# A change to a kernel

A Trainium2 kernel in raw Bass. Each change is traced through the code before it is run; then its result is given, and at the end why.

## The inputs

The reference program's inputs, by name, type and shape:

~~~text
x: float32 [4, 2048, 512]
ctx_1024: float32 [4, 154, 512]
itok_BxS_0_511: int32 [4, 2048]
L0_xattn_Wq: float32 [512, 512]
L0_xattn_Wkv: float32 [1024, 512]
L0_xattn_Wo: float32 [512, 512]
L0_ffn_w_gate: float32 [1536, 512]
L0_ffn_w_up: float32 [1536, 512]
L0_ffn_w_down: float32 [512, 1536]
~~~

## The kernel

This version passes the check below. Parts that the changes do not touch are left out, as marked.

~~~python
import itertools
from contextlib import ExitStack
import concourse.bass as bass
from concourse import mybir
F32 = mybir.dt.float32
F16 = mybir.dt.float16
# ... lines 7 to 12 stand in the diff
PEAK = bass.bass_isa.ReduceOp.max
P = 128
D = 512
DC = D // P
H, HD = 16, 32
W = 4
F = 1536
FC = F // P
QB = 32
BLK = 512
# ... lines 23 to 28 left out
KVSCALE = 2.0 ** -14
LOW = -3.0e38
UN = 4
UNITS = FC // UN
UE = UN * BLK
READY = 30
KEPT = 8
def need(eng, sem, value):
    if isinstance(value, int) and value <= 0:
        return
    eng.wait_ge(sem, value)
class Scope:
# ... lines 41 to 54 left out
    def sem(self, name):
        self.own.append(self.nc.alloc_semaphore(f"{self.tag}_{name}"))
        return self.own[-1]
    def sems(self, names):
        return {n: self.sem(n) for n in names.split()}
def chain(eng, sem):
    count = [0]
    def link(ins):
        count[0] += 1
        ins.then_inc(sem, 1)
        eng.wait_ge(sem, count[0])
    return link
def prepare(nc, keep, x, ctx_t, wkv_t, idx_t, wq_t, wo_t, gate_n, table, B, LKV):
    T = x.shape[0]
    NT = T // P
# ... lines 70 to 78 left out
    al = keep["alpha"]
# ... lines 80 to 85 left out
    with Scope(nc, "pr") as s:
# ... lines 87 to 105 left out
        names = "ctx wkv wq wo ids"
        loaded = {n: s.sem(f"{n}_in") for n in names.split()}
        gate_in = [s.sem(f"gate_in{i}") for i in range(2)]
        x_in = [s.sem(f"x_in{i}") for i in range(XB)]
# ... lines 110 to 115 left out
        def flat(t):
            return t.rearrange("p a b -> p (a b)")
        with nc.Block() as block:
            @block.sync
            def _(sp):
                sp.dma_start(fc[:, :], ctx_t).then_inc(loaded["ctx"], 16)
                sp.dma_start(fk[:, :], wkv_t).then_inc(loaded["wkv"], 16)
                sp.dma_start(fq[:, :], wq_t).then_inc(loaded["wq"], 16)
                sp.dma_start(fo[:, :], wo_t).then_inc(loaded["wo"], 16)
                sp.dma_start(ids[:, :], idx_t).then_inc(loaded["ids"], 16)
# ... lines 126 to 136 left out
            def _(dve):
# ... lines 138 to 146 left out
                dve.wait_ge(loaded["ctx"], 16)
                matrix_peak(pk1[:, 1:2], fc[:, :])
                dve.wait_ge(loaded["wkv"], 16)
                matrix_peak(pk1[:, 0:1], fk[:, :]).then_inc(m["peaks1"], 1)
                dve.wait_ge(loaded["wq"], 16)
                matrix_peak(pk2[:, 0:1], fq[:, :])
                dve.wait_ge(m["all1"], 1)
                link(nc.vector.tensor_scalar(al[:, 2:4], all1[:, :], 1e-30, 1.0 / SPAN, ALU.max, ALU.mult))
                nc.vector.reciprocal(unit1[:, :], al[:, 2:4]).then_inc(m["units1"], 1)
                dve.wait_ge(m["units1"], 1)
                nc.vector.tensor_scalar(flat(kw[0][:]), fk[:, :], unit1[:, 0:1], None, ALU.mult).then_inc(m["k_hi"], 1)
                dve.wait_ge(m["c_hi"], 1)
                nc.vector.scalar_tensor_tensor(out=flat(cx[1][:]), in0=fc[:, :], scalar=unit1[:, 1:2], in1=flat(cx[0][:]),
                                               op0=ALU.mult, op1=ALU.subtract).then_inc(m["c_lo"], 1)
                dve.wait_ge(m["k_hi"], 1)
                nc.vector.scalar_tensor_tensor(out=flat(kw[1][:]), in0=fk[:, :], scalar=unit1[:, 0:1], in1=flat(kw[0][:]),
                                               op0=ALU.mult, op1=ALU.subtract).then_inc(m["k_lo"], 1)
                dve.wait_ge(loaded["wo"], 16)
# ... lines 165 to 174 left out
                link(nc.vector.tensor_scalar(al[:, 0:2], all2[:, 0:2], 1e-30, 1.0 / SPAN, ALU.max, ALU.mult))
                link(nc.vector.tensor_scalar(al[:, 4:5], all2[:, 2:3], WMAX / SPAN, None, ALU.mult))
                nc.vector.reciprocal(unit2[:, 0:2], al[:, 0:2])
                nc.vector.reciprocal(unit2[:, 2:3], al[:, 4:5]).then_inc(m["units2"], 1)
# ... lines 179 to 186 left out
                dve.wait_ge(loaded["ids"], 16)
# ... lines 188 to 193 left out
                for i, (n, f) in enumerate((("wq", fq), ("wo", fo))):
                    hi, lo = keep[n]
                    nc.vector.tensor_scalar(flat(hi[:]), f[:, :], unit2[:, i:i + 1], None, ALU.mult).then_inc(m["q_hi"], 1)
                    dve.wait_ge(m["q_hi"], i + 1)
                    nc.vector.scalar_tensor_tensor(out=flat(lo[:]), in0=f[:, :], scalar=unit2[:, i:i + 1], in1=flat(hi[:]),
                                                   op0=ALU.mult, op1=ALU.subtract).then_inc(m["q_lo"], 1)
                    statistics(6)
                link(nc.vector.tensor_tensor(al[:, 8:9], al[:, 2:3], al[:, 3:4], ALU.mult))
                link(nc.vector.tensor_scalar(al[:, 9:10], al[:, 8:9], al[:, 0:1], float(HD) ** -0.5 / KVSCALE, ALU.mult, ALU.mult))
                link(nc.vector.tensor_scalar(al[:, 10:11], al[:, 8:9], al[:, 1:2], 1.0 / KVSCALE, ALU.mult, ALU.mult))
# ... lines 204 to 222 left out
            def _(act):
                todo = iter(enumerate(act_tiles))
                def moments(count):
                    for k, t in itertools.islice(todo, count):
# ... lines 227 to 229 left out
                        nc.scalar.activation(passed[:, 0, :], row, ACT.Identity, scale=1.0 / D,
# ... lines 231 to 233 left out
                        nc.scalar.activation(passed[:, 1, :], row, ACT.Square, scale=-1.0, bias=mv[:, t, 0:1],
                                             accum_out=mv[:, t, 1:2]).then_inc(m["moment"], 1)
                act.wait_ge(m["units1"], 1)
                nc.scalar.activation(flat(cx[0][:]), fc[:, :], ACT.Copy, scale=unit1[:, 1:2]).then_inc(m["c_hi"], 1)
                for n in range(NG):
                    i, half = n // 2, n % 2
                    act.wait_ge(m["kv_ready"], n + 1)
                    nc.scalar.activation(kv[0:rows_of(i), i, half * D:(half + 1) * D], pk[n % 4][0:rows_of(i), :], ACT.Copy,
                                         scale=KVSCALE).then_inc(m["kv_out"], 1)
# ... lines 243 to 269 left out
                nc.scalar.activation(y0[:, :], lnv[:, :], ACT.Exp, scale=-0.5).then_inc(m["ln"], 1)
# ... lines 271 to 296 left out
            def _(pe):
                def product(n, a, w, first=False, last=False):
                    i, half = n // 2, n % 2
                    for c in range(DC):
                        mm = nc.tensor.matmul(pk[n % 4][0:rows_of(i), :], cx[a][:, c, i * P:i * P + rows_of(i)],
                                              kw[w][:, c, half * D:(half + 1) * D],
                                              start=first and c == 0, stop=last and c == DC - 1)
                    return mm
# ... lines 305 to 320 left out
                for g in range(24):
# ... lines 322 to 325 left out
                    for c in range(4):
                        at = r * D + c * P
                        mm = nc.tensor.transpose(pt[g % 4][:, c * P:(c + 1) * P], src[:, at:at + P], keep["ident16"][:, :])
                    mm.then_inc(m["turned"], 1)
def attention(nc, keep, x, table, x1_d, hT_d, B):
    T = x.shape[0]
    NT = T // P
    NP = NT // 2
    KR, XR = 6, 8
    with Scope(nc, "at") as s:
# ... lines 336 to 340 left out
        raw, sc, ds, ex, pr = (s.sb(n, [P, 2, W, H], F32) for n in ("raw", "sc", "ds", "ex", "pr"))
# ... lines 342 to 351 left out
        x_in = [s.sem(f"x_in{i}") for i in range(XR)]
        x1_out = [s.sem(f"x1_out{i}") for i in range(XR)]
        hT_out = [s.sem(f"hT_out{i}") for i in range(2)]
        rows_in = [s.sem(f"rows_in{i}") for i in range(KR)]
        m = s.sems("xn xT xhi xrest xlo q prod raw sc top ds ex tot inv pr pv last half att aT ahi arest alo o x1 "
                   "nmean ssq sqe root rstd norm hn hT hT_sb peak consts reduced")
        wq, wo, ident = keep["wq"], keep["wo"], keep["ident32"]
# ... lines 359 to 361 left out
        slots = range(-3, NP + 6)
# ... lines 363 to 368 left out
        with nc.Block() as block:
            @block.sync
            def _(sp):
                for s_ in slots:
# ... lines 373 to 392 left out
            def _(act):
                def take_xn(t):
# ... lines 395 to 397 left out
                    nc.scalar.activation(xn[:, t % 2, :], xs[:, 2 * (p % XR) + t % 2, :], ACT.Identity,
                                         bias=keep["shift"][:, t:t + 1], scale=keep["rstd"][:, t:t + 1]).then_inc(m["xn"], 1)
# ... lines 400 to 413 left out
                def moments(t):
# ... lines 415 to 418 left out
                    nc.scalar.activation(passed[:, 0, :], row, ACT.Identity, scale=-1.0 / D,
# ... lines 420 to 424 left out
                def normalise(t):
# ... lines 426 to 428 left out
                    nc.scalar.activation(hn[:, t % 2, :], xs[:, 2 * (p % XR) + t % 2, :], ACT.Identity,
                                         bias=shift[:, k:k + 1], scale=rstd[:, k:k + 1]).then_inc(m["hn"], 1)
# ... lines 431 to 437 left out
                for s_ in slots:
# ... lines 439 to 475 left out
            def _(dve):
# ... lines 477 to 479 left out
                def product(t):
# ... lines 481 to 483 left out
                    nc.vector.tensor_tensor(keys, keys, psQ[t % 2][:, :].unsqueeze(1).to_broadcast([P, W, D]),
                                            ALU.mult).then_inc(m["prod"], 1)
                def scores(t):
                    dve.wait_ge(m["prod"], t + 1)
                    nc.vector.tensor_reduce(raw[:, t % 2], kv[:, t % KR, :, 0:D].rearrange("p w (h e) -> p w h e", h=H),
                                            AX.X, ALU.add).then_inc(m["raw"], 1)
# ... lines 490 to 498 left out
                for s_ in slots:
# ... lines 500 to 505 left out
                    if pair(s_):
                        scores(a)
                        scores(a + 1)
                        dve.wait_ge(m["raw"], a + 2)
                        nc.vector.scalar_tensor_tensor(
                            out=sc[:, :, :, :].rearrange("p a w h -> p (a w) h"), in0=raw[:, :, :, :].rearrange("p a w h -> p (a w) h"),
# ... lines 512 to 542 left out
            def _(pool):
# ... lines 544 to 579 left out
                for s_ in slots:
# ... lines 581 to 589 left out
            def _(pe):
                def project(out, hi, lo, w, slot):
                    todo = [(a, b, c) for c in range(DC) for a, b in ((hi, 0), (hi, 1), (lo, 0))]
                    for q, (a, b, c) in enumerate(todo):
                        mm = nc.tensor.matmul(out[:, :], a[:, slot, c, :], w[b][:, c, :],
                                              start=(q == 0), stop=(q == len(todo) - 1))
                    return mm
                def turn(out, a):
                    for c in range(DC):
                        mm = nc.tensor.matmul(out[:, c, :], a[:, c * P:(c + 1) * P], ident[:, :], is_transpose=True,
                                              start=(c == 0), stop=(c == DC - 1))
                    return mm
# ... lines 602 to 611 left out
                def query(t):
                    pe.wait_ge(m["xlo"], t + 1)
                    need(pe, m["prod"], t - 1)
                    project(psQ[t % 2], xhi, xlo, wq, t % 2).then_inc(m["q"], 1)
# ... lines 616 to 630 left out
                for s_ in slots:
# ... lines 632 to 665 left out
def quantiser(nc, link, scale, inv, peak, unit):
    link(nc.vector.tensor_scalar(scale, peak, unit, 1.0 / QMAX, ALU.mult, ALU.mult))
    link(nc.vector.tensor_scalar(scale, scale, TINY, None, ALU.max))
    link(nc.vector.reciprocal(inv, scale))
    link(nc.vector.tensor_tensor(inv, inv, unit, ALU.mult))
def feed(nc, keep, hT_d, hq_d, gate_d, up_d, gate_q, x1_d, out, NB, scale_d, mats):
    g, al_ = keep["g"], keep["alpha"]
    PAIRS = FC // 2
    NU = NB * UNITS
    HALF = FC * D // 2
    NBL = FC * D // QB
    HB = NBL // 2
    PIECES = 4
    PW = FC * D // PIECES
    LANE, STEP = 3, 18
    GR, QR, AR = 4, 4, 9
# ... lines 682 to 690 stand in the diff
    x1_v = x1_d.rearrange("(b n) p d -> b p n d", n=SUB)
    ready = [("kept", v) for v in (KEPT - 1, KEPT - 2, KEPT - 3)]
    here = [("kept", v) for v in range(KEPT - 3)] + [("ring", v) for v in range(KEPT + LOADED, READY)]
    there = [("load", v) for v in range(KEPT, KEPT + LOADED)]
    for a, b in itertools.zip_longest(here, there):
        ready += [e for e in (a, b) if e]
    waiting = list(range(AGAIN, AWAY))
    order, made, home = [], [], []
    for i in range(NU):
        late = made.count("late")
        if len(waiting) * (i + 1) // NU > len(waiting) * i // NU:
            order.append(waiting[late])
            made.append("late")
            home.append("load")
        else:
            where, v = ready[i - late]
            order.append(AWAY + v if v < KEPT else v - KEPT)
            home.append(where)
            made.append("done" if v in DONE else "dve" if made.count("act") > 2 * made.count("dve") else "act")
    def nth(i):
        return made[:i].count(made[i])
    def at_home(i):
# ... lines 713 to 718 stand in the diff
        ab, hq = s.sb("ab", [P, 2, UE], I16), s.sb("hq", [P, 2, DC * BLK], I16)
        t_h = s.sb("h_parts", [P, 2, 2, SUB, DC, P], F16)
        ah, al = t_h[:, 0], t_h[:, 1]
        raw = s.sb("raw", [P, UNITS, UE], F32)
        red, allm, unit = (s.sb(n, [P, 1], F32) for n in ("red_w", "all_w", "unit_w"))
        pp = [s.ps(f"pp{i}", [P, 2, BLK]) for i in range(4)]
        def flat(t):
            names = " ".join(f"a{i}" for i in range(len(t.shape) - 1))
            return t.rearrange(f"p {names} -> p ({names})") if len(t.shape) > 2 else t
        def shorts(t):
            return flat(t).bitcast(I16).rearrange("p (r d) -> p r d", d=UE)
        def floats(t):
            return flat(t).bitcast(F32).rearrange("p (r d) -> p r d", d=UE)
        gin_f = flat(t_gin[:, :, :])
        hb = [floats(ab[:, :, :])[:, 0, :], t_gin[:, GR - 1, :]]
        nat = gin_f[:, 0:2 * HALF].rearrange("p (h d) -> p h d", h=2)
        sig_f = flat(t_sig[:, :, :])
        wp, rp, sp_ = (t.rearrange("p (h d) -> p h d", h=2)
                       for t in (flat(t_ring[:, :, :]).bitcast(F32)[:, 0:2 * PW], sig_f[:, 0:2 * PW], sig_f[:, 2 * PW:4 * PW]))
        q16 = t_ring[:, QR - 1, 0:PW]
        sq_f = t_sq[:, :].bitcast(F32)
        peak, sc, rs, su = (sq_f[:, i * NBL:(i + 1) * NBL] for i in range(4))
        gin, ring, sig, sq = t_gin, t_ring, t_sig[:, 0:2], t_sq
        more = shorts(t_sig[:, :, :])[:, 4:6, :]
        neg = t_sq[:, :].bitcast(I16)
# ... lines 744 to 750 stand in the diff
                  for n in ("gate_all", "up_all"))
        fo_ui, fo_gp = raw, t_gin[:, 2:4, :]
        fo_uq, fo_gq = more, ring[:, 0:2, :]
        fo_o = hq[:, :, :].rearrange("p a d -> p (a d)").bitcast(F32)
        fo_oq = ring[:, 2, :]
        xb = flat(t_h[:, :, :, :, :, :]).bitcast(F32).rearrange("p (b n d) -> p b n d", b=2, n=SUB)
        h_in, hq_out = [s.sem(f"h_in{i}") for i in range(2)], [s.sem(f"hq_out{i}") for i in range(2)]
        hq_in = [s.sem(f"hq_in{i}") for i in range(2)]
        stored = [s.sem(f"stored{i}") for i in range(UNITS)]
        nat_in, piece_in = [s.sem(f"nat_in{i}") for i in range(2)], [s.sem(f"piece_in{i}") for i in range(2)]
# ... lines 761 to 767 stand in the diff
                   "hq ah al mm out peak w_peak w_red w_all w_scales w_sent w_q w_real w_hi w_lo "
                   "gq_act gq_dve ab sig sq gpeak g2 mag gp neg ga_late ga_act ga_dve ua prod "
                   "fsig fsq fgp fgq fuq fo foq foh fol fmm y")
        hpk, hpk_v, hpk_p = whole_peak(nc, s, m, "h", keep["h_peak"][:, :])
        gpk, gpk_v, gpk_p = whole_peak(nc, s, m, "g", keep["gate_peak"][:, :])
        ppk, ppk_v, ppk_p = whole_peak(nc, s, m, "p", keep["gated_peak"][:, :])
        upk, upk_v, upk_p = whole_peak(nc, s, m, "u", keep["up_peak"][:, :])
        opk, opk_v, opk_p = whole_peak(nc, s, m, "o", keep["o_peak"][:, :])
        def kept_w(i, part, j):
            t = keep[mats[i][2]][part]
            return t.rearrange("p a b -> p (a b)")[:, j * PW:(j + 1) * PW]
        def lane(n):
            i, k = (n - LANE) // STEP, (n - LANE) % STEP
            return (i, k) if 0 <= i < 2 else (None, None)
        def first_units(n):
            return [u for u in range(NU) if 2 * (u // 3) + (u % 3 == 2) == n]
# ... lines 784 to 791 stand in the diff
            return ring[:, u % QR, :] if u < AWAY else kept(u - AWAY)
        def again(v):
            if v < KEPT:
                return kept(v)
            r = (v - KEPT) % AR
            return wide[:, r, :] if r < 2 * GR else ring[:, 0, :]
        def stored_first(r):
            return len(range(r, AWAY, QR))
        def have_gq(eng, u):
            if u % 3 == 0:
                eng.wait_ge(m["gq_act"], u // 3 + 1)
            else:
                eng.wait_ge(m["gq_dve"], u - u // 3)
        def gq_free(eng, u):
            if QR <= u < AWAY:
                eng.wait_ge(gq_out[u % QR], 16 * (u // QR))
                eng.wait_ge(m["sig"], u - QR + 1)
        def sig_free(eng, k):
            if k < NU + 2:
                need(eng, m["gpeak"], k - 1)
            else:
                eng.wait_ge(m["sq"], k - 1)
        def sq_free(eng, k):
            if k <= NU:
                need(eng, m["gpeak"], k)
            elif k <= NU + READY:
                eng.wait_ge(m["g2"], k - NU)
            else:
                x = k - NU - READY
# ... lines 821 to 837 stand in the diff
                if u >= AWAY:
                    eng.wait_ge(kept_out[u - AWAY], 16)
                else:
                    eng.wait_ge(again_out[u % AR], 16 * (u // AR + 1))
        def have_magnitude(eng, i):
            if made[i] == "done":
                u = order[i]
                eng.wait_ge(m["mag"], DONE.index(u - AWAY if u >= AWAY else u + KEPT) + 1)
# ... lines 846 to 853 stand in the diff
            if late(n):
                eng.wait_ge(m["fgp"], n - AGAIN + 1)
            else:
                eng.wait_ge(m["fo"], n + 1)
        with nc.Block() as block:
            @block.sync
            def _(sp):
                def load_h(b):
                    if b < NB:
                        need(sp, m["hq"], b - 1)
# ... lines 864 to 868 left out
                def load_piece(i, j):
# ... lines 870 to 873 left out
                    for v, dst in enumerate((rp, sp_)):
# ... lines 875 to 878 left out
                def load_hq(b):
                    if b < NB:
                        sp.wait_ge(m["al"], NB + b - 1)
                        if b < 2:
                            sp.wait_ge(hq_out[b], 16 * (NB // 2))
                        sp.dma_start(hq[:, b % 2, :], hq_d[b]).then_inc(hq_in[b % 2], 16)
                def load_gate(u):
                    if u < NU:
                        if u < GR:
                            sp.wait_ge(m["w_lo"], 2 * PIECES)
                            sp.wait_ge(m["hq"], NB)
                            sp.wait_ge(stored[u % UNITS], 16 * (u // UNITS + 1))
                        else:
                            have_gq(sp, u - GR)
                            sp.wait_ge(m["ab"], u - GR + 1)
                            sp.wait_ge(stored[u % UNITS], 16 * (u // UNITS + 1))
                        sp.dma_start(gin[:, u % GR, :], gate_d[u // UNITS, u % UNITS]).then_inc(gate_in[u % GR], 16)
                def load_again(w):
                    if w < AGAIN:
                        if w < AR:
                            sp.wait_ge(m["sig"], NU)
                            sp.wait_ge(m["ab"], NU)
                            for r in range(QR):
                                sp.wait_ge(gq_out[r], 16 * stored_first(r))
# ... lines 903 to 933 stand in the diff
                            sp.wait_ge(again_out[n % AR], 16 * (n // AR + 1))
                        sp.dma_start(wide[:, n % FG, :], gate_q[n]).then_inc(fg_in[n % FG], 16)
                def load_last_up(n):
                    if n < NU:
# ... lines 938 to 944 stand in the diff
                        if b < 2:
                            sp.wait_ge(m["prod"], NU)
                        else:
                            sp.wait_ge(y_out[b % 2], 16 * (b // 2))
                        sp.dma_start(xb[:, b % 2], x1_v[b]).then_inc(x_in[b % 2], 16)
                load_h(0)
                load_h(1)
                load_natural(0)
                for n in range(NU):
                    b, q = n // UNITS, n % UNITS
                    i, k = lane(n)
                    if i is not None:
                        if k == 3:
                            sp.wait_ge(m["w_scales"], i + 1)
                            for v, t in enumerate((rs, su)):
# ... lines 960 to 971 left out
                load_hq(0)
                for u in range(GR):
                    load_gate(u)
                for n in range(NU):
                    if n % UNITS == 0:
                        load_hq(n // UNITS + 1)
                    for u in first_units(n):
                        load_gate(u + GR)
                    if n >= SECOND:
# ... lines 981 to 991 stand in the diff
                for n in range(-3, NU + UNITS):
                    load_last_gated(n + 6)
                    load_last_up(n + 6)
                    if n == -2:
                        load_x(0)
                        load_x(1)
                    if n >= UNITS and n % UNITS == UNITS - 1:
                        load_x(n // UNITS + 1)
            @block.gpsimd
            def _(pool):
                def store_h(b):
                    pool.wait_ge(m["hq"], b + 1)
                    pool.dma_start(hq_d[b], hq[:, b % 2, :]).then_inc(hq_out[b % 2], 16)
                def store_raw(n):
                    pool.wait_ge(m["peak"], n + 1)
                    to, n = (gate_d, n) if n < NU else (up_d, n - NU)
                    pool.dma_start(to[n // UNITS, n % UNITS], raw[:, n % UNITS, :]).then_inc(stored[n % UNITS], 16)
                def store_gate(u):
                    if u < AWAY:
                        have_gq(pool, u)
                        pool.dma_start(gate_q[u], integers(u)).then_inc(gq_out[u % QR], 16)
                def store_gated(v):
                    pool.wait_ge(m["g2"], v + 1)
                    if v < KEPT:
                        pool.dma_start(gate_q[AWAY + v], again(v)).then_inc(kept_out[v], 16)
                    else:
                        pool.dma_start(gate_q[v - KEPT], again(v)).then_inc(again_out[(v - KEPT) % AR], 16)
                hpk_p(pool)
                store_h(0)
                for n in range(NU):
                    b, q = n // UNITS, n % UNITS
                    store_raw(n)
                    if q == 0 and b + 1 < NB:
# ... lines 1025 to 1029 left out
                gpk_p(pool)
                for n in range(NU):
                    if n == SECOND:
                        ppk_p(pool)
                    for u in first_units(n):
                        store_gate(u)
                    if n >= 1:
                        store_raw(NU + n - 1)
                    for v in second_units(n - 1):
                        store_gated(v)
# ... lines 1040 to 1046 stand in the diff
                        pool.wait_ge(m["y"], (b + 1) * SUB)
                        pool.dma_start(out_v[b], xb[:, b % 2]).then_inc(y_out[b % 2], 16)
                    else:
                        for t in range(SUB):
                            pool.wait_ge(m["y"], b * SUB + t + 1)
                            pool.dma_start(out_v[b][:, t, :], xb[:, b % 2, t, :]).then_inc(y_out[b % 2], 16)
                pool.wait_ge(y_out[(NB - 1) % 2], 16 * ((NB + 1) // 2 - 1 + SUB) if NB % 2 else 16 * (NB // 2 - 1 + SUB))
                pool.wait_ge(y_out[NB % 2], 16 * (NB // 2))
            @block.vector
            def _(dve):
                link = chain(dve, m["dve"])
                def split(b):
                    if b < NB:
                        dve.wait_ge(m["hq"], b + 1)
                    else:
                        dve.wait_ge(hq_in[b % 2], 16 * ((b - NB) // 2 + 1))
                    need(dve, m["mm"], (b - 1) * PAIRS)
                    hi, lo = (t[:, b % 2].rearrange("p n c t -> p (n c t)") for t in (ah, al))
                    nc.vector.tensor_copy(hi, hq[:, b % 2, :]).then_inc(m["ah"], 1)
                    dve.wait_ge(m["ah"], b + 1)
                    nc.vector.tensor_tensor(lo, hq[:, b % 2, :], hi, ALU.subtract).then_inc(m["al"], 1)
                def raw_peak(n):
                    dve.wait_ge(m["out"], 2 * n + 2)
                    to, k = ("gate_peak", n) if n < NU else ("up_peak", n - NU)
                    nc.vector.tensor_reduce(keep[to][:, k:k + 1], raw[:, n % UNITS, :], AX.X, ALU.max,
# ... lines 1072 to 1083 left out
                def weight_unit(i):
# ... lines 1085 to 1087 left out
                    link(nc.vector.reciprocal(unit[:, :], al_[:, a:a + 1]))
                    nc.vector.tensor_scalar(su, sc, unit[:, 0:1], None, ALU.mult).then_inc(m["w_scales"], 1)
# ... lines 1090 to 1105 left out
                for n in range(NU):
                    b, q = n // UNITS, n % UNITS
                    if q == 0 and b + 1 < NB:
                        split(b + 1)
                    if n == NU - 2:
                        split(NB)
# ... lines 1112 to 1134 left out
                def gate_integers(u):
                    if 0 <= u < NU and u % 3:
                        dve.wait_ge(gate_in[u % GR], 16 * (u // GR + 1))
                        gq_free(dve, u)
                        if u >= AWAY:
                            dve.wait_ge(m["mm"], NB * PAIRS)
                        nc.vector.tensor_scalar(integers(u), gin[:, u % GR, :], g[:, 5:6], None, ALU.mult).then_inc(m["gq_dve"], 1)
                def sigmoid_integer(k, a):
                    dve.wait_ge(m["sig"], k + 1)
                    sq_free(dve, k)
                    nc.vector.tensor_scalar(sq[:, :], sig[:, a, :], 65536.0, 65535.0, ALU.mult, ALU.min).then_inc(m["sq"], 1)
                    dve.wait_ge(m["sq"], k + 1)
                def first(u):
                    sigmoid_integer(u, u % 2)
                    gate_integers(u + 2)
                    dve.wait_ge(m["ab"], u + 1)
                    nc.vector.tensor_tensor_reduce(out=sig[:, u % 2, :], in0=ab[:, u % 2, :], in1=sq[:, :], scale=1.0,
                                                   scalar=0.0, op0=ALU.mult, op1=ALU.max,
                                                   accum_out=keep["gated_peak"][:, u:u + 1]).then_inc(m["gpeak"], 1)
                def second(v):
                    sigmoid_integer(NU + v, v % 2)
                    nc.vector.scalar_tensor_tensor(out=again(v), in0=sq[:, :], scalar=g[:, 7:8], in1=again(v),
                                                   op0=ALU.mult, op1=ALU.mult).then_inc(m["g2"], 1)
                gate_integers(1)
                for n in range(NU):
                    if n % UNITS == 1 and n // UNITS + 1 < NB:
                        split(NB + n // UNITS + 1)
                    for u in first_units(n):
                        first(u)
                    if n == SECOND - 1:
                        dve.wait_ge(m["gpeak"], NU)
                        ppk_v(dve)
                    if n == SECOND:
# ... lines 1168 to 1180 left out
                def last_product(n):
                    dve.wait_ge(m["fuq"], n + 1)
                    if n == 0:
                        dve.wait_ge(m["ga_late"], NU - READY)
                    need(dve, m["foq"], n)
                    if late(n):
                        dve.wait_ge(m["fgq"], n - AGAIN + 1)
# ... lines 1188 to 1192 left out
                for i in range(-2, NU):
                    k = i + 2
                    if k < NU and made[k] == "late":
                        x = nth(k)
                        sigmoid_integer(NU + READY + x, 0)
                        need(dve, m["ga_late"], x)
                        if x == 0:
                            dve.wait_ge(m["mm"], 2 * NB * PAIRS)
                        nc.vector.tensor_tensor(late_gp, gated(k), sq[:, :], ALU.mult).then_inc(m["gp"], 1)
                    k = i + 1
                    if 0 <= k < NU and made[k] == "dve":
                        x = nth(k)
                        have_gated(dve, k)
                        need(dve, m["ga_dve"], x)
                        dve.wait_ge(m["gp"], made[:k + 2].count("late"))
                        nc.vector.tensor_scalar(neg[:, :], gated(k), -1.0, None, ALU.mult).then_inc(m["neg"], 1)
                        dve.wait_ge(m["neg"], x + 1)
                        nc.vector.tensor_tensor(gated(k), gated(k), neg[:, :], ALU.max).then_inc(m["ga_dve"], 1)
                    if i >= 0:
                        dve.wait_ge(m["ua"], i + 1)
# ... lines 1213 to 1220 stand in the diff
                opk_v(dve)
                last_product(0)
                dve.wait_ge(m["o_all"], 1)
                quantiser(nc, link, g[:, 12:13], g[:, 13:14], opk[:, :], g[:, 11:12])
                nc.vector.tensor_tensor(g[:, 14:15], g[:, 12:13], al_[:, 6:7], ALU.mult).then_inc(m["o_scales"], 1)
                dve.wait_ge(m["o_scales"], 1)
                def sum_out(b, t):
                    k = b * SUB + t
                    dve.wait_ge(m["fmm"], k + 1)
# ... lines 1230 to 1236 left out
                for n in range(-3, NU + UNITS):
                    k = n + 5
                    if late(k):
                        x = k - AGAIN
                        dve.wait_ge(m["fsig"], x + 1)
                        need(dve, m["fgp"], x)
                        nc.vector.tensor_scalar(sq[:, :], sig[:, x % 2, :], 65536.0, 65535.0, ALU.mult, ALU.min).then_inc(m["fsq"], 1)
# ... lines 1244 to 1263 left out
            def _(act):
                def quantise(b):
                    act.wait_ge(h_in[b % 2], 16 * (b // 2 + 1))
                    need(act, m["al"], b - 1)
                    need(act, hq_out[b % 2], 16 * (b // 2))
                    nc.scalar.activation(hq[:, b % 2, :], hb[b % 2], ACT.Copy,
                                         scale=g[:, 1:2]).then_inc(m["hq"], 1)
                def evict(n, h):
                    act.wait_ge(m["mm"], 2 * n + h + 1)
                    if h == 0:
                        need(act, stored[n % UNITS], 16 * (n // UNITS))
                    nc.scalar.activation(raw[:, n % UNITS, h * 2 * BLK:(h + 1) * 2 * BLK],
# ... lines 1276 to 1278 left out
                for n in range(NU):
# ... lines 1280 to 1285 left out
                    if q == 0 and b + 1 < NB:
# ... lines 1287 to 1289 left out
                def first(u):
                    act.wait_ge(gate_in[u % GR], 16 * (u // GR + 1))
                    if u % 3 == 0:
                        gq_free(act, u)
                        if u >= AWAY:
                            act.wait_ge(m["mm"], NB * PAIRS)
                        nc.scalar.activation(integers(u), gin[:, u % GR, :], ACT.Copy, scale=g[:, 5:6]).then_inc(m["gq_act"], 1)
                    need(act, m["gpeak"], u - 1)
                    nc.scalar.activation(ab[:, u % 2, :], gin[:, u % GR, :], ACT.Abs, scale=g[:, 5:6]).then_inc(m["ab"], 1)
                    have_gq(act, u)
                    nc.scalar.activation(sig[:, u % 2, :], integers(u), ACT.Sigmoid, scale=g[:, 4:5]).then_inc(m["sig"], 1)
                def second(v):
                    k = NU + v
                    if v >= KEPT:
                        w = v - KEPT
                        act.wait_ge(again_in[w % AR], 16 * (w // AR + 1))
                    sig_free(act, k)
                    nc.scalar.activation(sig[:, k % 2, :], again(v), ACT.Sigmoid, scale=g[:, 4:5]).then_inc(m["sig"], 1)
                def magnitude(v):
                    if v < KEPT:
                        act.wait_ge(kept_out[v], 16)
                    else:
                        act.wait_ge(again_out[(v - KEPT) % AR], 16 * ((v - KEPT) // AR + 1))
                    nc.scalar.activation(again(v), again(v), ACT.Abs).then_inc(m["mag"], 1)
                act.wait_ge(m["g_scales"], 1)
                act.wait_ge(m["w_lo"], 2 * PIECES)
                act.wait_ge(m["hq"], NB)
# ... lines 1317 to 1330 left out
                for i in range(-AHEAD, NU):
                    k = i + AHEAD
                    if k < NU and made[k] == "late":
                        x = nth(k)
                        have_gated(act, k)
                        act.wait_ge(m["sq"], NU + READY + x)
                        nc.scalar.activation(sig[:, 0, :], gated(k), ACT.Sigmoid, scale=g[:, 4:5]).then_inc(m["sig"], 1)
                    if i == 0:
                        act.wait_ge(m["u_scales"], 1)
                        act.wait_ge(gq_out[1], 16 * stored_first(1))
                        act.wait_ge(gq_out[2], 16 * stored_first(2))
                        act.wait_ge(gq_out[3], 16 * stored_first(3))
# ... lines 1343 to 1350 stand in the diff
                        nc.scalar.activation(ua[:, i % 3, :], from_up, ACT.Abs, scale=g[:, 10:11]).then_inc(m["ua"], 1)
                    k = i + 1
                    if 0 <= k < NU and made[k] == "act":
                        have_gated(act, k)
                        nc.scalar.activation(gated(k), gated(k), ACT.Abs).then_inc(m["ga_act"], 1)
                    if 0 <= k < NU and made[k] == "late":
                        act.wait_ge(m["gp"], nth(k) + 1)
                        nc.scalar.activation(gated(k), late_gp, ACT.Abs, scale=g[:, 7:8]).then_inc(m["ga_late"], 1)
                def last_up(k):
# ... lines 1360 to 1366 stand in the diff
                last_up(0)
                last_up(1)
                act.wait_ge(m["o_scales"], 1)
                for n in range(-3, NU):
                    k = n + 3
                    if 0 <= k < NU:
                        act.wait_ge(m["fo"], k + 1)
                        need(act, m["fol"], k)
                        nc.scalar.activation(fo_oq, fo_o, ACT.Copy, scale=g[:, 13:14]).then_inc(m["foq"], 1)
# ... lines 1376 to 1379 left out
                    if late(k):
                        x = k - AGAIN
                        act.wait_ge(fg_in[k % FG], 16 * (k // FG + 1))
                        need(act, m["fsq"], x - 1)
                        nc.scalar.activation(sig[:, x % 2, :], wide[:, k % FG, :], ACT.Sigmoid, scale=g[:, 4:5]).then_inc(m["fsig"], 1)
                    k = n + 5
                    if late(k):
                        x = k - AGAIN
                        act.wait_ge(m["fgp"], x + 1)
                        need(act, m["fo"], k - 1)
                        nc.scalar.activation(fo_gq[:, k % 2, :], fo_gp[:, x % 2, :], ACT.Copy, scale=g[:, 7:8]).then_inc(m["fgq"], 1)
            @block.tensor
            def _(pe):
                for b in range(2 * NB):
                    pe.wait_ge(m["al"], b + 1)
                    wt = keep["gate" if b < NB else "up"]
                    if b == NB:
                        pe.wait_ge(m["w_lo"], PIECES)
                    for pair in range(PAIRS):
                        k = b * PAIRS + pair
                        need(pe, m["out"], k - 3)
                        for h in range(2):
                            f = (2 * pair + h) * P
                            todo = [(w, a, c) for c in range(DC) for w, a in ((0, ah), (0, al), (1, ah))]
                            for q, (w, a, c) in enumerate(todo):
                                mm = nc.tensor.matmul(pp[k % 4][:, h, :], wt[w][:, c, f:f + P], a[:, b % 2, :, c, :],
                                                      start=(q == 0), stop=(q == len(todo) - 1))
                        mm.then_inc(m["mm"], 1)
                wt = keep["down"]
                pe.wait_ge(m["out"], 2 * NB * PAIRS)
                for b in range(NB):
                    for q in range(UNITS):
                        pe.wait_ge(m["fol"], b * UNITS + q + 1)
                        for t in range(SUB):
# ... lines 1414 to 1417 left out
                            for i, (a, w, f) in enumerate(todo):
                                mm = nc.tensor.matmul(pp[k % 8 // 2][:, k % 2, :], a[b % 2][:, f, t * P:(t + 1) * P], wt[w][:, f, :],
                                                      start=(q == 0 and i == 0), stop=(q == UNITS - 1 and i == len(todo) - 1))
                            if q == UNITS - 1:
                                mm.then_inc(m["fmm"], 1)
def build(nc, x, ctx_t, idx_t, wq_t, wkv_t, wo_t, gate_n, up_n, up_t, down_n, down_t, out, B, LKV):
    T = x.shape[0]
    NT, NB = T // P, T // BLK
# ... lines 1426 to 1428 left out
    gate_d = nc.dram_tensor("gate_scratch", [NB, UNITS, P, UE], F32).ap()
    up_d = nc.dram_tensor("up_scratch", [NB, UNITS, P, UE], F32).ap()
    gate_q = nc.dram_tensor("gate_integers", [NB * UNITS, P + 1, UE], I16).ap()[:, 0:P, :]
    hq_d = nc.dram_tensor("h_integers", [NB, P + 1, DC * BLK], I16).ap()[:, 0:P, :]
    scale_d = nc.dram_tensor("weight_scales", [2, 2, F * D // QB], F32).ap()
    U3 = NB * UNITS
    with Scope(nc, "kept") as s:
# ... lines 1436 to 1442 left out
        with Scope(nc, "kept") as s_gate:
            keep["gate_all"] = s_gate.sb("gate", [P, 2, DC, F], F16)
            keep["gate"] = [keep["gate_all"][:, i] for i in range(2)]
            with Scope(nc, "kept") as s_att:
                for n in ("wq", "wo"):
# ... lines 1448 to 1453 left out
            with Scope(nc, "kept") as s_up:
                for n, shape in (("up", [P, 2, DC, F]), ("down", [P, 2, FC, D])):
                    keep[n + "_all"] = s_up.sb(n, shape, F16)
                    keep[n] = [keep[n + "_all"][:, i] for i in range(2)]
                feed(nc, keep, hT_d, hq_d, gate_d, up_d, gate_q, x1_d, out, NB, scale_d,
                     [(up_n, up_t, "up", 5, F), (down_n, down_t, "down", 6, D)])
def kernel(x, ctx_1024, itok_BxS_0_511, L0_xattn_Wq, L0_xattn_Wkv, L0_xattn_Wo, L0_ffn_w_gate, L0_ffn_w_up,
# ... lines 1461 to 1486 left out
    args = [nc.dram_tensor(f"in_{n}", a.shape, mybir.dt.from_np(a.dtype), kind="ExternalInput").ap()
            for n, a in arrays.items()]
    out = nc.dram_tensor("out", (B * LQ, D), mybir.dt.float32, kind="ExternalOutput").ap()
# ... lines 1490 to 1492 left out
~~~

## The check

Each version is built for the chip and then run in the instruction-level simulator with its race detector on. The run must end, and the outputs must be finite and agree with the reference within bounds. A version can fail by a data race, a semaphore race, a deadlock, NaN or inf, wrong values, a read of memory that it has not written, or a refusal by the build. The simulator fills memory that was never written with NaN and refuses most reads of bytes that still belong to an earlier tile.

## Change 1, to the kernel above

~~~diff
--- before.py
+++ after.py
@@ -7,6 +7,7 @@
 I16 = mybir.dt.int16
 U16 = mybir.dt.uint16
 I32 = mybir.dt.int32
+BF16 = mybir.dt.bfloat16
 ALU = mybir.AluOpType
 ACT = mybir.ActivationFunctionType
 AX = mybir.AxisListType
@@ -682,9 +683,9 @@
     AGAIN = READY - KEPT
     AWAY = NU - KEPT
     SECOND = NU - READY // 2
-    DONE = list(range(KEPT)) + [v for v in range(KEPT, READY) if v - KEPT >= AGAIN - AR][:3]
+    DONE = list(range(KEPT)) + [v for v in range(KEPT, READY) if v - KEPT >= AGAIN - AR][:5]
     LOADED = AGAIN - AR
-    WQ, UR = 4, 4
+    WQ = 4
     FG, FU = 4, 3
     hT_v = hT_d.rearrange("(b n) p d -> b p n d", n=SUB)
     out_v = out.rearrange("(b n p) d -> b p n d", p=P, n=SUB)
@@ -713,6 +714,20 @@
         return home[:i].count(home[i])
     from_dram = [i for i in range(NU) if order[i] < NU - UNITS]
     place = {order[i]: i for i in range(NU)}
+    loaded = [i for i in range(NU) if home[i] == "load"]
+    def assign(slots, users):
+        slots, chosen = dict(slots), {}
+        for i in users:
+            name = min(slots, key=lambda n: slots[n])
+            chosen[i] = (name, slots[name])
+            slots[name] = i
+        return chosen, slots
+    residents = {("unit", order[i]): i for i in range(NU) if home[i] != "load"}
+    g_slot, g_last = assign({**{("wq", j): -1 for j in range(WQ)}, **residents}, loaded)
+    u_slots, u_last = assign({**{("up", j): -1 for j in range(4)}, **{("raw", n % UNITS): place[n] for n in range(NU - UNITS, NU)}},
+                             from_dram)
+    def uses(chosen, users, i):
+        return len([k for k in users if k <= i and chosen[k][0] == chosen[i][0]])
     with Scope(nc, "ff") as s:
         t_gin, t_ring = s.sb("gin", [P, GR, UE], F32), s.sb("ring", [P, QR, UE], I16)
         t_sig, t_sq = s.sb("sig", [P, 3, UE], F32), s.sb("sq", [P, UE], U16)
@@ -744,7 +759,7 @@
         wide = shorts(t_gin[:, :, :])
         spare = shorts(keep["gate_all"][:, :, :, :])
         ua = ring[:, 1:4, :]
-        junk = sig[:, 1, :]
+        junk = flat(sig[:, 1, :]).bitcast(BF16).rearrange("p (r d) -> p r d", d=UE)
         in_up = floats(keep["up_all"][:, :, :, :])
         in_h, late_gp = (floats(t_h[:, :, :, :, :, :])[:, i, :] for i in range(2))
         oh, ol = ([keep[n][:, a].rearrange("p c f -> p (c f)").rearrange("p (f t) -> p f t", t=BLK) for a in range(2)]
@@ -761,7 +776,8 @@
         gate_in, gq_out = [s.sem(f"gate_in{i}") for i in range(GR)], [s.sem(f"gq_out{i}") for i in range(QR)]
         again_in, again_out = [s.sem(f"again_in{i}") for i in range(AR)], [s.sem(f"again_out{i}") for i in range(AR)]
         kept_out = [s.sem(f"kept_out{i}") for i in range(KEPT)]
-        wq_in, u_in = [s.sem(f"wq_in{i}") for i in range(WQ)], [s.sem(f"u_in{i}") for i in range(UR)]
+        g_in = {n: s.sem(f"g_in_{n[0]}{n[1]}") for n in dict.fromkeys(g_slot[i][0] for i in loaded)}
+        u_in = {n: s.sem(f"u_in_{n[0]}{n[1]}") for n in dict.fromkeys(u_slots[i][0] for i in from_dram)}
         fg_in, fu_in = [s.sem(f"fg_in{i}") for i in range(FG)], [s.sem(f"fu_in{i}") for i in range(FU)]
         x_in, y_out = [s.sem(f"x_in{i}") for i in range(2)], [s.sem(f"y_out{i}") for i in range(2)]
         m = s.sems("h_red h_all g_red g_all p_red p_all u_red u_all o_red o_all dve h_scales g_scales u_scales o_scales "
@@ -784,8 +800,7 @@
         def second_units(n):
             return [v for v in range(READY) if SECOND + v // 2 == n]
         def magnitude_at(n):
-            j = n - SECOND - 3
-            return [DONE[j]] if 0 <= j < len(DONE) else []
+            return [v for j, v in enumerate(DONE) if n == SECOND + max(3 + j if v < KEPT else 0, v // 2 + 2)]
         def kept(j):
             return spare[:, j, :] if j < 6 else more[:, j - 6, :]
         def integers(u):
@@ -821,17 +836,14 @@
                 need(eng, m["gp"], x)
                 at = [i for i in range(NU) if made[i] == "late"][x]
                 need(eng, m["ga_dve"], made[:max(at - 1, 0)].count("dve"))
-        def wq_slot(i):
-            j = at_home(i)
-            return hq[:, j % WQ, :] if j % WQ < 2 else ab[:, j % WQ - 2, :]
         def gated(i):
-            if home[i] == "load":
-                return wq_slot(i)
-            u = order[i]
-            return again(u - AWAY if u >= AWAY else u + KEPT)
+            kind, j = g_slot[i][0] if home[i] == "load" else ("unit", order[i])
+            if kind == "wq":
+                return hq[:, j, :] if j < 2 else ab[:, j - 2, :]
+            return again(j - AWAY if j >= AWAY else j + KEPT)
         def have_gated(eng, i):
             if home[i] == "load":
-                eng.wait_ge(wq_in[at_home(i) % WQ], 16 * (at_home(i) // WQ + 1))
+                eng.wait_ge(g_in[g_slot[i][0]], 16 * uses(g_slot, loaded, i))
             else:
                 u = order[i]
                 eng.wait_ge(m["g2"], (u - AWAY if u >= AWAY else u + KEPT) + 1)
@@ -846,8 +858,8 @@
             else:
                 eng.wait_ge(m["ga_" + made[i]], nth(i) + 1)
         def u_slot(i):
-            j = from_dram.index(i)
-            return (in_up[:, j % UR, :] if j % UR < 3 else in_h)
+            kind, j = u_slots[i][0]
+            return raw[:, j, :] if kind == "raw" else in_up[:, j, :] if j < 3 else in_h
         def late(n):
             return AGAIN <= n < AWAY
         def fg_free(eng, n):
@@ -903,31 +915,21 @@
                         else:
                             sp.wait_ge(again_out[w % AR], 16 * (w // AR))
                         sp.dma_start(again(KEPT + w), gate_q[w]).then_inc(again_in[w % AR], 16)
-                def load_gated(i):
-                    if home[i] == "load":
-                        j, u = at_home(i), order[i]
-                        if j < WQ:
-                            sp.wait_ge(m["al"] if j < 2 else m["gpeak"], 2 * NB if j < 2 else NU)
-                        else:
-                            sp.wait_ge(m["prod"], [k for k in range(NU) if home[k] == "load"][j - WQ] + 1)
-                        if not late(u):
-                            sp.wait_ge(again_out[u % AR], 16 * (u // AR + 1))
-                        sp.dma_start(wq_slot(i), gate_q[u]).then_inc(wq_in[j % WQ], 16)
                 def load_up(i):
-                    if i in from_dram:
-                        j, u = from_dram.index(i), order[i]
-                        if j < UR:
-                            sp.wait_ge(m["mm"], 2 * NB * PAIRS)
-                        else:
-                            sp.wait_ge(m["ua"], from_dram[j - UR] + 1)
-                        sp.wait_ge(stored[u % UNITS], 16 * (NB + u // UNITS + 1))
-                        sp.dma_start(u_slot(i), up_d[u // UNITS, u % UNITS]).then_inc(u_in[j % UR], 16)
+                    (kind, j), prior = u_slots[i]
+                    u = order[i]
+                    if prior < 0:
+                        sp.wait_ge(m["mm"], 2 * NB * PAIRS)
+                    else:
+                        sp.wait_ge(m["ua"], prior + 1)
+                    sp.wait_ge(stored[u % UNITS], 16 * (NB + u // UNITS + 1))
+                    sp.dma_start(u_slot(i), up_d[u // UNITS, u % UNITS]).then_inc(u_in[kind, j], 16)
                 def load_last_gated(n):
                     if n < NU:
                         if n >= FG:
                             fg_free(sp, n - FG)
                         else:
-                            sp.wait_ge(m["prod"], max(place[u] for u in range(AGAIN - AR, AGAIN) if u % AR == n) + 1)
+                            sp.wait_ge(m["prod"], max(g_last["unit", u] for u in range(AGAIN - AR, AGAIN) if u % AR == n) + 1)
                         if n >= AWAY:
                             sp.wait_ge(kept_out[n - AWAY], 16)
                         elif not late(n):
@@ -938,7 +940,7 @@
                         if n >= FU:
                             sp.wait_ge(m["fuq"], n - FU + 1)
                         else:
-                            sp.wait_ge(m["ua"], max(place[u] for u in range(NU - UNITS, NU)) + 1)
+                            sp.wait_ge(m["ua"], u_last["raw", n] + 1)
                         sp.dma_start(fo_ui[:, n % FU, :], up_d[n // UNITS, n % UNITS]).then_inc(fu_in[n % FU], 16)
                 def load_x(b):
                     if b < NB:
@@ -981,11 +983,8 @@
                         sp.wait_ge(m["peak"], NU + n - 1)
                         load_again(2 * (n - SECOND))
                         load_again(2 * (n - SECOND) + 1)
-                for i in range(-4, NU):
-                    if i + 4 < NU:
-                        load_gated(i + 4)
-                    if 0 <= i + 3 < NU:
-                        load_up(i + 3)
+                for i in from_dram:
+                    load_up(i)
                 for n in range(3):
                     load_last_gated(n)
                     load_last_up(n)
@@ -1040,7 +1039,23 @@
                 store_raw(2 * NU - 1)
                 for v in second_units(NU - 1):
                     store_gated(v)
+                def load_gated(i):
+                    (kind, j), prior = g_slot[i]
+                    u = order[i]
+                    if prior >= 0:
+                        pool.wait_ge(m["prod"], prior + 1)
+                    elif j < 2:
+                        pool.wait_ge(m["al"], 2 * NB)
+                    else:
+                        pool.wait_ge(m["gpeak"], NU)
+                    if not late(u):
+                        pool.wait_ge(again_out[u % AR], 16 * (u // AR + 1))
+                    pool.dma_start(gated(i), gate_q[u]).then_inc(g_in[kind, j], 16)
+                for i in loaded[:WQ]:
+                    load_gated(i)
                 upk_p(pool)
+                for i in loaded[WQ:]:
+                    load_gated(i)
                 opk_p(pool)
                 for b in range(NB):
                     if b < NB - 1:
@@ -1213,8 +1228,8 @@
                         have_magnitude(dve, i)
                         if i == 0:
                             dve.wait_ge(m["sq"], NU + READY)
-                        need(dve, m["prod"], i)
-                        nc.vector.tensor_tensor_reduce(out=junk, in0=gated(i), in1=ua[:, i % 3, :], scale=1.0,
+                        need(dve, m["prod"], i - 1)
+                        nc.vector.tensor_tensor_reduce(out=junk[:, i % 2, :], in0=gated(i), in1=ua[:, i % 3, :], scale=1.0,
                                                        scalar=0.0, op0=ALU.mult, op1=ALU.max,
                                                        accum_out=keep["o_peak"][:, i:i + 1]).then_inc(m["prod"], 1)
                 dve.wait_ge(m["prod"], NU)
@@ -1343,8 +1358,7 @@
                     if i >= 0:
                         need(act, m["prod"], i - 2)
                         if i in from_dram:
-                            j = from_dram.index(i)
-                            act.wait_ge(u_in[j % UR], 16 * (j // UR + 1))
+                            act.wait_ge(u_in[u_slots[i][0]], 16 * uses(u_slots, from_dram, i))
                             from_up = u_slot(i)
                         else:
                             from_up = raw[:, order[i] % UNITS, :]
@@ -1360,7 +1374,7 @@
                     if 0 <= k < NU:
                         act.wait_ge(fu_in[k % FU], 16 * (k // FU + 1))
                         if k < 2:
-                            act.wait_ge(m["prod"], max(place[u] for u in range(AWAY + 6, NU)) + 1)
+                            act.wait_ge(m["prod"], max(g_last["unit", u] for u in range(AWAY + 6, NU)) + 1)
                         else:
                             act.wait_ge(m["fo"], k - 1)
                         nc.scalar.activation(fo_uq[:, k % 2, :], fo_ui[:, k % FU, :], ACT.Copy, scale=g[:, 10:11]).then_inc(m["fuq"], 1)
~~~

### Trace

1. Hunks in order.
   - Import: adds `BF16`.
   - `DONE` takes five ring units instead of three, and `UR` goes.
   - `assign` maps loaded gated units onto four `wq` slots plus the resident unit slots, and DRAM up units onto four `up` slots plus three `raw` slots.
   - `junk` becomes two bf16 halves of `sig[:, 1]`.
   - `wq_in`/`u_in` become `g_in`/`u_in`, one semaphore per slot.
   - `magnitude_at` is rescheduled.
   - `gated`, `have_gated`, `u_slot` and `load_up` follow the new maps.
   - `load_gated` moves from SP to Pool, around `upk_p`.
   - The last-pass waits use `g_last`/`u_last`.
   - The `prod` wait is relaxed to `i - 1`.

2. Sizes. `UNITS` = 3 and `NU = 3*NB`. `NB` is `T // BLK` = 8192 // 512 = 16. So NU = 48 is used for hand counts: AWAY 40, AGAIN 22, SECOND 33, LOADED 13.

3. Order by hand. Late units fall at i = 2, 5, 7, 10, 13, 15, 18, ..., 47. Residents fall at 0, 1, 3, 4, 8, 11, 14, 17, 20, 24, ..., 46. Loaded units are the remaining 31 places: 2, 5, 6, 7, 9, 10, 12, ..., 47. Order[0], [1], [3] are units 47, 46, 45.

4. `g_slot`. Places 2, 5, 6, 7 take the `wq` slots with prior -1. Then 9 takes unit 47 (prior 0), 10 takes prior 1, 12 prior 2, 13 prior 3, 25 prior 11, 34 prior 17. Residents and loaded together cover every i, so priors run consecutively and stay at least nine behind. Could `pool.wait_ge(m["prod"], prior + 1)` block its own consumer? ACT asks for a late k at `i + AHEAD`, and `AHEAD` is unprinted. A lag of nine tolerates any lookahead up to eight. Pool issues in increasing i, and priors never decrease, so no cycle forms.

5. `u_slots`. i = 2, 4, 5, 6 take `up` slots with prior -1. i = 7 takes raw 2 (prior 0), 8 takes raw 1 (prior 1), 9 takes prior 2, 10 takes raw 0 (prior 3). The lag is about seven. `ua(prior)` precedes i, and SP issues loads in the same order. ACT's `need(act, m["prod"], i - 2)` depends on Pool loads, not on later SP loads. That also ends without a cycle.

6. Does overwriting a resident slot hit its store? Slot unit 47 is `kept(7)`, which `store_gated(7)` reads. `magnitude(7)` waits `kept_out[7]` before `mag`, and `prod` 0 waits for `mag`. For other residents, `magnitude` or `have_gated` waits `kept_out` or `again_out` before `prod`. Every slot's store has therefore landed.

7. Semaphore counts. For i = 9, `g_in["unit",47]` is expected at 16 × 1. For `wq` 0, i = 2 wants 16 and its next user, i = 12, wants 32. That second load waits `prod` 3, after i = 2 was consumed, so no two DMAs are in flight on one semaphore. `u_in` behaves alike behind `ua`.

8. RAW on `gate_q[22]`, read by Pool's `load_gated(2)`, which has no `again_out` wait because the unit is late. SP used to hold the `gq_out` waits. Pool has passed `m["g2"]` for v = 29; that follows ACT's `again_in`, and SP issued those loads only after `gq_out[r], 16 * stored_first(r)`. The writes are ordered. Non-late units wait `again_out` on Pool directly.

9. WAR on `raw`. i = 7 loads raw 2 while `store_raw(2 * NU - 1)` may still read it. `load_up(7)` waits `ua` 1 and `stored[0]` for unit 24, not `stored[2]` in full. What orders the final store? Pool issues `load_gated(2)` after it. ACT's `have_gated(2)` waits that load's `g_in` at i = 2 - AHEAD, before `ua(0)` if AHEAD is at least 2. The Trainium skill's DMA page says a SWDGE DMA raises its semaphore from all 16 engines, and each increment lands only after every earlier write of that engine. The store's writes follow its reads, so `g_in` implies the store is done. This rests on AHEAD ≥ 2 and on the checker modelling that order. DVE consumes late units at `i + 2`, which makes a smaller AHEAD unlikely.

10. Raw 1 and raw 0 were stored earlier on Pool's queue, so the same argument covers them. `load_last_up(n)` waits `u_last["raw", n] + 1`, the last reader of each slot.

11. `junk`. 2048 fp32 words are 8192 B, giving two rows of 2048 bf16. Product i reuses the half of i - 2 and waits `prod >= i - 1`, which includes it. `sig[:, 1]` was last read for `sq` NU + READY, which is awaited at i = 0; late sigmoids use `sig[:, 0]`. The maximum goes to fp32 `o_peak`, and its reduction is a max, not a low-precision sum. VectorE computes in fp32, so the bf16 output should not round the peak. The only new form is a bitcast of an offset slice; byte-wise it is aligned.

12. `ua[:, i % 3]` is rewritten after `need(act, m["prod"], i - 2)`, which covers its user i - 3. The relaxed DVE wait therefore does not expose it.

13. `magnitude_at`. v = 0..7 gives SECOND + 3..10; v = 21..25 gives +12, +13, +13, +14, +14. The maximum is 47 = NU - 1. Order follows `DONE`, so `DONE.index + 1` matches `mag`. v = 25 is stored by Pool at n = 46 and awaited by ACT at 47. The earlier plan awaited v = 21 at n = 44, the very trip that stored it, so slack has grown. The loop containing the call is left out.

14. Last pass. `wide[n]` waits `g_last` for units 18, 19, 20, 21 by residue. `fo_uq` on `more` waits `g_last` of 46 and 47. `fo_gq`, `fo_gp` and `oh` follow `o_scales`, after all products. `xb` waits `prod` NU.

15. Pool before `upk_p`: the four loads wait `al` 2NB, `gpeak` NU and `again_out[0]`, none of which needs `upk`. New semaphores add about twenty to roughly 120 named in this scope, below the 256 on the core, of which some are reserved. No remaining printed line uses `UR`, `wq_in` or `wq_slot`.

16. No fault follows from the printed lines. The riskiest new access is the load into `raw[2]` over the final up store; ACT's `g_in` wait for the first late unit, queued behind that store on Pool, closes it. The expected result is a pass, with a DRAM-store/raw race as the main alternative.

Verdict before the run: it passes the check (chance of passing: 75 in 100).

### Result

The version passed the check.

## Why change 1 passed

A near version deadlocked:

~~~text
DeadlockException: Deadlock detected!
simulate(): machine quiescent with 42 timeline(s) still parked — deadlock:
  core 0 I-10865: parked on SemWait { wait: SyncWait { sync_type: semaphore, id: 216, ant_name: Some("ff_mag"), wait_mode: sem_ge_imm, wait_value: Some(13), wait_reg: None }, receive_overhead_ns: 11 }
  core 0 I-12773: parked on SemWait { wait: SyncWait { sync_type: semaphore, id: 213, ant_name: Some("ff_sq"), wait_mode: sem_ge_imm, wait_value: Some(92), wait_reg: None }, receive_overhead_ns: 8 }
[cut]
~~~

From that version to this one:

~~~diff
--- before.py
+++ after.py
@@ -801,5 +801,5 @@
             return [v for v in range(READY) if SECOND + v // 2 == n]
         def magnitude_at(n):
-            return [v for j, v in enumerate(DONE) if n == max(SECOND + 3 + j, SECOND + v // 2 + 2)]
+            return [v for j, v in enumerate(DONE) if n == SECOND + max(3 + j if v < KEPT else 0, v // 2 + 2)]
         def kept(j):
             return spare[:, j, :] if j < 6 else more[:, j - 6, :]
~~~

The easiest break is the last entry of `DONE`. With five ring units, `DONE` is 0..7 followed by 21..25, so v = 25 has j = 12. `SECOND = NU - READY // 2` is NU - 15, so the last trip of a loop over `NU` is SECOND + 14.

The near version used `max(SECOND + 3 + j, SECOND + v // 2 + 2)`. For v = 25 this gives SECOND + max(15, 14) = NU, a trip that never comes. The other twelve units fit, so `mag` ends at 12. `have_magnitude` asks for `DONE.index(...) + 1`, which is 13 for v = 25. This is the parked wait on `ff_mag`, likely DVE's.

The line `SECOND + max(3 + j if v < KEPT else 0, v // 2 + 2)` drops the 3 + j term for ring units. They fall at SECOND + 12, 13, 13, 14, 14, all inside the loop and in `DONE` order.

The `ff_sq` wait for 92 is likely ACT's `NU + READY + x`, with NU = 48 and x = 14, left behind by the stalled DVE.

The rule comes from the code: every unit in `DONE` needs a trip below `NU`. The loop that calls `magnitude_at` is left out. The message fits it.

On a chip. No chip run of this version is shown, and a pass in the simulator leaves that open.

The trace in hindsight. The forecast was right. Step 13 decided it: its trips +12, +13, +13, +14, +14 and maximum NU - 1 recount correctly, though the calling loop is left out.

Step 15 is false in "New semaphores add about twenty": at NU = 48, priors stop at 26, so 14 `g_in` and 7 `u_in` replace 8, a net 13.

Steps 4 and 9 rested on the unprinted `AHEAD`, and step 9 guessed at it. If the near version's 92 is ACT's wait for the late unit at i = 39, `AHEAD` is likely at least 3, since `prod` stopped at 33 and blocks ACT at i = 36. The pass settles the `raw[2]` load and the bf16 `junk` doubts for the checker.

To carry over. When a list of units spread over loop trips grows, compute the trip of its last entry and compare it with the loop's last index. A unit scheduled past the end is never issued, and the wait that counts it parks for ever.
